# A change to a kernel

A Trainium2 kernel in raw Bass. Each change is traced through the code before it is run; then its result is given, and at the end why.

## The inputs

From the reference program:

~~~python
kernel_name = 'mk_xattn_ffn_d2_seqx_r4_9f5bfe'
~~~

The reference program's inputs, by name, type and shape:

~~~text
x: float32 [8, 256, 512]
ctx_2048: float32 [8, 256, 512]
mask_SxS2_bc0: bool [256, 256]
mask_BxS2_bk0: bool [8, 256]
L0_xattn_Wq: float32 [512, 512]
L0_xattn_bq: float32 [512]
L0_xattn_Wk: float32 [128, 512]
L0_xattn_bk: float32 [128]
L0_xattn_Wv: float32 [128, 512]
L0_xattn_bv: float32 [128]
L0_xattn_Wo: float32 [512, 512]
L0_xattn_bo: float32 [512]
L0_ffn_w1: float32 [1365, 512]
L0_ffn_w3: float32 [1365, 512]
L0_ffn_w2: float32 [512, 1365]
L1_ffn_router_w: float32 [32, 512]
L1_ffn_gate_w: float32 [32, 192, 512]
L1_ffn_up_w: float32 [32, 192, 512]
L1_ffn_down_w: float32 [32, 512, 192]
~~~

## The kernel

This version passes the check below. Parts that the changes do not touch are left out, as marked.

~~~python
from contextlib import ExitStack
import numpy as np
import concourse.bass as bass
from concourse import mybir
F32 = mybir.dt.float32
F16 = mybir.dt.float16
I32 = mybir.dt.int32
U32 = mybir.dt.uint32
U8 = mybir.dt.uint8
ALU = mybir.AluOpType
ACT = mybir.ActivationFunctionType
AX = mybir.AxisListType
P = 128
BATCH, SEQ, DM = 8, 256, 512
TOKENS = BATCH * SEQ
TT = SEQ // P
FT = DM // P
HEADS, GROUPS, HD = 32, 8, 16
HPG = HEADS // GROUPS
KVW = GROUPS * HD
HIDDEN = int(2 * DM * 4 / 3)
HT = -(-HIDDEN // P)
HPAD = HT * P
HPAIRS = -(-HT // 2)
EXPERTS, INTER, TOPK = 32, 192, 4
TILES = TOKENS // P
BS = 256
NBLK = TOKENS * TOPK // BS + EXPERTS - 1
SLOTS = NBLK * BS
EPS = 1e-5
MASKED = -60000.0
ZERO_RUN = 504
ZERO_RUNS = SLOTS * 2 * DM // (P * BATCH * ZERO_RUN)
ROW_PAD = 4 * HD
ROW_MAX = ROW_PAD + 1
ROWS_A = ROW_MAX
ROWS_B = ROW_MAX + 3
# ... lines 38 to 44 stand in the diff
    if isinstance(n, int):
        return view[n]
    names = " ".join("bcde"[:len(view.shape) - 2])
    return view[bass.ds(n, 1)].rearrange(f"o a {names} -> (o a) {names}")
def early(n):
    return isinstance(n, int) and n < 2
def pipeline(eng, first, second, third):
    first(0, 0)
    first(1, 1)
    second(0, 0)
    first(2, 0)
    second(1, 1)
    third(0, 0)
    with eng.Fori(1, NBLK // 2) as i:
        for u in range(2):
            n = 2 * i + u
            first(n + 1, 1 - u)
            second(n, u)
            third(n - 1, 1 - u)
    second(NBLK - 1, 0)
    third(NBLK - 2, 1)
    third(NBLK - 1, 0)
def build(nc, x_d, ctx_d, ctxT_d, mq_d, mk_d, pad_d, wq_d, bq_d, wk_d, bk_d, wv_d, bv_d, wo_d, bo_d,
          w1_d, w3_d, w2_d, rw_d, gu_d, da_d, db_d, out_d):
    def dram(name, shape, dt):
        return nc.dram_tensor(name, shape, dt, kind="Internal").ap()
    q_dram = dram("q_dram", (2, DM, SEQ), F16)
    k_dram = dram("k_dram", (2, KVW, SEQ), F16)
    m_dram = dram("m_dram", (3, TT * HEADS, P), F16)
    padbias_dram = dram("padbias_dram", (BATCH, SEQ), F16)
    x3_dram = dram("x3_dram", (TOKENS, DM), F32)
    xn_dram = dram("xn_dram", (TOKENS, 2 * DM), F16)
    slots_dram = dram("slots_dram", (SLOTS, 2 * DM), F16)
    y_dram = dram("y_dram", (SLOTS, DM), F32)
    eid_dram = dram("eid_dram", (P,), I32)
    ctx = ExitStack()
    with ctx:
        def sb(name, shape, dt, scope=ctx):
            return scope.enter_context(nc.sbuf_tensor(name, shape, dt))
        def sem(name):
            return ctx.enter_context(nc.semaphore(name))
        bank = ctx.enter_context(nc.psum_tensor("bank", [P, 8, 512], F32))
# ... lines 87 to 99 left out
def dense_layers(nc, dense, sb, sem, bank, ident, ident16, ones16, route_w, route_e,
# ... lines 101 to 105 left out
    wq16 = t("wq16", [P, 2, FT, DM], F16)
    wk16 = t("wk16", [P, 2, FT, KVW], F16)
    wv16 = t("wv16", [P, 2, FT, KVW], F16)
    wo16 = t("wo16", [P, 2, FT, DM], F16)
# ... lines 110 to 112 left out
    w2t = t("w2t", [P, HT, DM], F16)
# ... lines 114 to 123 left out
    with ExitStack() as prologue:
        prepare(nc, prologue, sb, sem, bank, ident, ident16, ones16, wq16, wk16, wv16, wo16, rw16, w1t, w3t,
# ... lines 126 to 131 left out
    xTf16 = t("xTf16", [P, 2, FT, SEQ], F16)
# ... lines 133 to 147 left out
    ctx16 = t("ctx16", [P, 2, TT, DM], F16)
    ctxT_kept = t("ctxT_kept", [P, 2, FT, SEQ], F16)
    res = t("res", [P, TT, DM], F32)
    xn = t("xn", [P, TT, DM], F32)
    xT16 = t("xT16", [P, 2, FT, SEQ], F16)
    xs16 = t("xs16", [P, TT, 2, DM], F16)
# ... lines 154 to 156 left out
    rstd = t("rstd", [P, TT], F32)
    nothing = t("nothing", [1, 3], F32)
    eps_col = t("eps_col", [P, TT], F32)
    probs = t("probs", [P, 8, 1024], F32)
    attn_raw = t("attn_raw", [P, 2, HPG, SEQ], F32)
    inv_sum = t("inv_sum", [P, 4, HPG, 4], F32)
    shared = t("shared", [P, 6, 1024], F32)
    tanh_a = shared[:, 0, :].rearrange("p (a n) -> p a n", a=2)
    gate_b = shared[:, 1, :].rearrange("p (a n) -> p a n", a=2)
    g32 = shared[:, 2, :].rearrange("p (a n) -> p a n", a=2)
    g16 = shared[:, 3:6, :].rearrange("p a n -> p (a n)").bitcast(F16).rearrange(
        "p (s h n) -> p s h n", s=2, h=2 * HPAIRS)
    e32 = shared[:, 0:2, :].rearrange("p a n -> p (a n)").rearrange("p (e n) -> p e n", e=FT)
    p32 = shared[:, 2:4, :].rearrange("p a n -> p (a n)").rearrange("p (e n) -> p e n", e=FT)
    p16 = shared[:, 4:6, :].rearrange("p a n -> p (a n)").bitcast(F16).rearrange(
        "p (s e n) -> p s e n", s=2, e=FT)
    ch_neg = t("ch_neg", [P, FT], F32)
    ch_bias = t("ch_bias", [P, FT], F32)
    ch_sum = t("ch_sum", [P, FT], F32)
    ch_inv = t("ch_inv", [P, FT], F32)
    lg_neg = t("lg_neg", [P, TT], F32)
    lg_exp = t("lg_exp", [P, TT, EXPERTS], F32)
    lg_sum = t("lg_sum", [P, TT], F32)
    lg_inv = t("lg_inv", [P, TT], F32)
    lg_prob = t("lg_prob", [P, TT, EXPERTS], F32)
    top8 = t("top8", [P, TT, 8], F32)
    idx8 = t("idx8", [P, TT, 8], U32)
    top_sum = t("top_sum", [P, TT], F32)
    top_inv = t("top_inv", [P, TT], F32)
    names = ("x_loaded ctx_loaded ctxT_loaded k_stored k_stacked q_stored q_stacked m_stored m_stacked "
             "x3_stored xn_stored zeroed ctxT_hi ctxT_lo ctx_hi ctx_lo f_stats f_rstd xf_ready f_transposed "
             "f_hi f_lo v_ready q_ready q_hi k_split v_placed q_split biased a_ready a_reduced "
             "m_turned m_split stats_ready rstd_ready xn_ready transposed hi_ready lo_ready "
             "b_ready exp_done pv_done raw_kept o_turned o_ready wo_ready x1_ready "
             "up1_ready up3_ready tanh_ready g_ready g_hi g_lo down_ready rows_hi rows_lo s_ready max_ready "
             "e_ready p_ready p_hi p_lo ch_ready x3_ready logits_ready lmax_ready lexp_ready "
             "front_step dve_step poolf_step pool_step ones_set").split()
    s = {n: sem(n) for n in names}
    S_SCALE = float(np.float32(1.0) / np.sqrt(np.float32(DM)))
# ... lines 196 to 209 stand in the diff
        def then(self, ins, alone=False):
            self.n += 1
            ins.then_inc(self.sem, 1)
            if alone:
                wait_apart(self.eng, self.sem, self.b * self.per + self.n)
            else:
                self.eng.wait_ge(self.sem, self.b * self.per + self.n)
        def end(self):
            assert self.n == self.per, self.n
    def wait_apart(dve, semaphore, value):
        dve.wait_ge(semaphore, value)
        dve.memset(nothing[:, 0:1], 0.0)
    def all_steps(eng, front, step):
        front(0)
        with eng.Fori(0, BATCH - 1) as b:
            step(b, True)
        step(BATCH - 1, False)
    block = dense.enter_context(nc.Block())
    @block.sync
    def _(sp):
        def sp_wait(semaphore, value):
            value = sp.snap(value)
            sp.wait_ge(s["ones_set"], 5)
            sp.wait_ge(semaphore, value)
        def rows(dram, b):
            return pick(dram.rearrange("(b t p) c -> b p t c", b=BATCH, p=P), b)
        def load_x(b):
            sp.dma_start(xin[:], pick(x_d, b).rearrange("(t p) d -> p t d", p=P)).then_inc(s["x_loaded"], 16)
        def load_ctx(b):
            sp.dma_start(ctx_raw[:], pick(ctx_d, b).rearrange("(t p) d -> p t d", p=P)).then_inc(s["ctx_loaded"], 16)
        def load_ctxT(b):
            sp.dma_start(ctxT_raw[:], pick(ctxT_d, b).rearrange("(t p) k -> p t k", p=P)
                         ).then_inc(s["ctxT_loaded"], 16)
        def stack_keys_queries(c):
            sp.wait_ge(s["k_split"], c + 1)
            for part in (HI, LO):
                sp.dma_start(k_dram[part], k16[:, part, :]).then_inc(s["k_stored"], 16)
            sp.wait_ge(s["k_stored"], c * 32 + 32)
            for i, part in enumerate((HI, LO, HI, LO)):
                sp.dma_start(k_stack[i * HD:(i + 1) * HD],
                             k_dram[part].rearrange("(g d) k -> d g k", d=HD)).then_inc(s["k_stacked"], 16)
# ... lines 251 to 254 left out
            for part in (HI, LO):
                sp.dma_start(q_dram[part].rearrange("(t p) q -> p t q", p=P),
                             q16[:, part]).then_inc(s["q_stored"], 16)
            sp.wait_ge(s["q_stored"], c * 32 + 32)
            for i, part in enumerate((HI, HI, LO, LO)):
                sp.dma_start(q_stack[i * HD:(i + 1) * HD],
                             q_dram[part].rearrange("(h d) q -> d h q", d=HD)).then_inc(s["q_stacked"], 16)
# ... lines 262 to 276 left out
        def step(b, front_too, load_next=True):
            c = b + 1
            if front_too:
                sp_wait(s["ctx_lo"], b + 1)
# ... lines 281 to 287 left out
            if front_too:
# ... lines 289 to 295 left out
            sp.wait_ge(s["rows_hi"], b * 4 + 4)
            sp.wait_ge(s["rows_lo"], b * 4 + 4)
            sp.dma_start(rows(xn_dram, b), xs16[:].rearrange("p t s d -> p t (s d)")).then_inc(s["xn_stored"], 16)
# ... lines 299 to 311 left out
    def _(pool):
        def context_low(c):
            pool.wait_ge(s["ctxT_hi"], c + 1)
            pool.tensor_tensor(ctxT16[:, LO], ctxT_raw[:], ctxT16[:, HI], ALU.subtract).then_inc(s["ctxT_lo"], 1)
# ... lines 316 to 327 left out
        def step(b, front_too):
# ... lines 329 to 333 left out
            if front_too:
# ... lines 335 to 337 left out
            pool.tensor_tensor(ctx16[:, LO], ctx_raw[:], ctx16[:, HI], ALU.subtract).then_inc(s["ctx_lo"], 1)
            inverse_deviation(LN2)
            if front_too:
                add_bias(b + 1)
            for hp in range(HPAIRS):
                w = pair_width(hp)
                pool.wait_ge(s["g_hi"], b * HPAIRS + hp + 1)
                pool.tensor_tensor(g16[:, LO, 2 * hp:2 * hp + w // SEQ, :].rearrange("p h n -> p (h n)"),
                                   g32[:, hp % 2, 0:w],
                                   g16[:, HI, 2 * hp:2 * hp + w // SEQ, :].rearrange("p h n -> p (h n)"),
                                   ALU.subtract).then_inc(s["g_lo"], 1)
            for ln in (LN3, LN4):
                inverse_deviation(ln)
                for tt in range(TT):
                    n = TT * (ln - LN3) + tt + 1
                    pool.wait_ge(s["rows_hi"], b * 4 + n)
                    pool.tensor_tensor(xs16[:, tt, LO], xn[:, tt], xs16[:, tt, HI],
                                       ALU.subtract).then_inc(s["rows_lo"], 1)
                if ln == LN3:
                    for et in range(FT):
                        pool.wait_ge(s["p_hi"], b * FT + et + 1)
                        pool.tensor_tensor(p16[:, LO, et], p32[:, et], p16[:, HI, et],
                                           ALU.subtract).then_inc(s["p_lo"], 1)
# ... lines 361 to 364 left out
    def _(act):
        def front_high(c):
            for i in range(2):
                act.wait_ge(s["f_transposed"], c * 2 + i + 1)
                act.copy(xTf16[:, HI, 2 * i:2 * i + 2, :].rearrange("p t n -> p (t n)"),
                         bank[:, 5 - i, :]).then_inc(s["f_hi"], 1)
        def queries_high(c, hts):
            for ht in hts:
                act.wait_ge(s["q_ready"], c * FT + ht // 2 * 2 + 2)
                act.activation(q16[:, HI, ht], bank[:, 5 - ht // 2, (ht % 2) * SEQ:(ht % 2 + 1) * SEQ],
                               ACT.Identity, bias=bq_col[:, ht:ht + 1]).then_inc(s["q_hi"], 1)
# ... lines 376 to 378 left out
        def step(b, front_too):
            def high_part(which, first_bank):
                for i in range(2):
                    act.wait_ge(s["transposed"], b * 6 + 2 * which + i + 1)
                    act.copy(xT16[:, HI, 2 * i:2 * i + 2, :].rearrange("p t n -> p (t n)"),
                             bank[:, first_bank + i, :]).then_inc(s["hi_ready"], 1)
# ... lines 385 to 395 left out
            if front_too:
                front_high(b + 1)
            high_part(T_ATTN_OUT, 6)
            if front_too:
                queries_high(b + 1, range(FT))
            high_part(T_FFN, 2)
            for hp in range(HPAIRS + 1):
                if hp < HPAIRS:
                    w = pair_width(hp)
                    act.wait_ge(s["up1_ready"], b * HPAIRS + hp + 1)
                    if hp >= 2:
                        act.wait_ge(s["g_ready"], b * HPAIRS + hp - 1)
                    act.activation(tanh_a[:, hp % 2, 0:w], bank[:, 2 * (hp % 2), 0:w], ACT.Tanh,
                                   scale=half_s1[:, 0:1]).then_inc(s["tanh_ready"], 1)
                if hp >= 1:
                    j = hp - 1
                    w = pair_width(j)
                    act.wait_ge(s["g_ready"], b * HPAIRS + j + 1)
                    act.copy(g16[:, HI, 2 * j:2 * j + w // SEQ, :].rearrange("p h n -> p (h n)"),
                             g32[:, j % 2, 0:w]).then_inc(s["g_hi"], 1)
            def rows_high(ln):
                for tt in range(TT):
                    act.wait_ge(s["xn_ready"], b * 6 + 2 * ln + tt + 1)
                    act.copy(xs16[:, tt, HI], xn[:, tt]).then_inc(s["rows_hi"], 1)
            act.wait_ge(s["xn_stored"], b * 16 + 16)
            rows_high(LN3)
            for et in range(FT):
                act.wait_ge(s["max_ready"], b * FT + et + 1)
                act.activation(e32[:, et], bank[:, et, :], ACT.Exp, bias=ch_bias[:, et:et + 1], scale=S_SCALE,
                               accum_out=ch_sum[:, et:et + 1]).then_inc(s["e_ready"], 1)
            for et in range(FT):
                act.wait_ge(s["p_ready"], b * FT + et + 1)
                act.copy(p16[:, HI, et], p32[:, et]).then_inc(s["p_hi"], 1)
            rows_high(LN4)
            high_part(T_ROUTER, 0)
            act.wait_ge(s["lmax_ready"], b + 1)
            for tt in range(TT):
                act.activation(lg_exp[:, tt], bank[:, 7, tt * EXPERTS:(tt + 1) * EXPERTS], ACT.Exp,
                               bias=lg_neg[:, tt:tt + 1],
                               accum_out=lg_sum[:, tt:tt + 1]).then_inc(s["lexp_ready"], 1)
# ... lines 436 to 444 stand in the diff
        def turn(src, banks, signal, before=()):
            for ft in range(FT):
                if ft == 2:
                    for semaphore, value in before:
                        pe.wait_ge(semaphore, value)
                for tt in range(TT):
                    last = pe.transpose(
                        bank[:, banks[ft // 2], (ft % 2) * SEQ + tt * P:(ft % 2) * SEQ + (tt + 1) * P],
                        src[:, tt, ft * P:(ft + 1) * P], ident[:])
                if ft % 2 == 1:
                    last.then_inc(s[signal], 1)
        def keys_values(c):
            pe.wait_ge(s["ctxT_hi"], c + 1)
            pe.wait_ge(s["ctxT_lo"], c + 1)
            three(bank[0:KVW, 4, 0:SEQ], lambda p, i: wk16[:, p, i, :], lambda p, i: ctxT16[:, p, i, :],
                  FT)
            for kt in range(TT):
                last = three(bank[:, 4, SEQ + kt * KVW:SEQ + (kt + 1) * KVW],
                             lambda p, i: ctxT16[:, p, i, kt * P:(kt + 1) * P],
                             lambda p, i: wv16[:, p, i, :], FT)
            last.then_inc(s["v_ready"], 1)
        def turn_front(c):
# ... lines 467 to 477 stand in the diff
        def scores_a(c, units):
            for u in units:
                g, half, qt = u // 4, u // 2 % 2, u % 2
                if u >= 2:
                    pe.wait_ge(s["a_reduced"], c * UNITS_A + u - 1)
                out = bank[:, 6 + u % 2, :]
                pe.matmul(out.rearrange("p (a n) -> p a n", a=2), ident16[:],
                          mask_q[:, qt, :].unsqueeze(1).to_broadcast([P, 2, SEQ]), start=True, stop=True)
                for r in range(2):
                    h = HPG * g + 2 * half + r
                    last = pe.matmul(out[:, r * SEQ:(r + 1) * SEQ],
                                     q_stack[0:ROWS_A, h, qt * P:(qt + 1) * P],
                                     k_stack[0:ROWS_A, g, :], start=False, stop=True,
                                     skip_group_check=True)
                last.then_inc(s["a_ready"], 1)
        def turn_maxima(c):
            pe.wait_ge(s["a_reduced"], c * UNITS_A + UNITS_A)
            pe.transpose(bank[:, 6, 0:P], neg_max[:].rearrange("p t h -> p (t h)"),
                         ident[:]).then_inc(s["m_turned"], 1)
        def front(c):
            keys_values(c)
            turn_front(c)
            queries(c, range(FT))
            stacked(c)
            scores_a(c, range(UNITS_A))
            turn_maxima(c)
        def step(b, front_too):
            c = b + 1
            def scores_b(u):
                gg, kt, j = u // 8, u // 4 % 2, u % 4
                g = 4 * gg + j
                if u >= 3:
                    pe.wait_ge(s["exp_done"], b * UNITS_B + u - 2)
                for half in range(2):
                    out = bank[:, 2 * (u % 3) + half, :]
                    pe.matmul(out.rearrange("p (a n) -> p a n", a=2), ident16[:],
                              mask_k[:, kt, :].unsqueeze(1).to_broadcast([P, 2, SEQ]), start=True, stop=True)
                    h = HPG * g + 2 * half
                    last = pe.matmul(out, k_stack[0:ROWS_B, g, kt * P:(kt + 1) * P],
                                     q_stack[0:ROWS_B, h:h + 2, :].rearrange("k h q -> k (h q)"),
                                     start=False, stop=True, skip_group_check=True)
                last.then_inc(s["b_ready"], 1)
            def pv(quartet):
                gg, kt = quartet // 2, quartet % 2
                pe.wait_ge(s["exp_done"], b * UNITS_B + 4 * quartet + 4)
                if quartet == 2:
                    pe.wait_ge(s["raw_kept"], b * 2 + 1)
                for half in range(2):
                    for j in range(4):
                        last = pe.matmul(bank[32 * j:32 * j + 32, 6 + half, :], v_ones[:, kt, 4 * gg + j, :],
                                         probs[:, 4 * (quartet % 2) + j, half * 512:(half + 1) * 512],
                                         start=(kt == 0), stop=(kt == TT - 1), tile_position=(0, 32 * j))
                last.then_inc(s["pv_done"], 1)
            pe.wait_ge(s["m_stacked"], b * 32 + 32)
            for u in range(UNITS_B):
                scores_b(u)
                if u in (6, 10, 14):
                    pv((u - 6) // 4)
            pv(3)
            if front_too:
                keys_values(c)
            pe.wait_ge(s["raw_kept"], b * 2 + 2)
            for qt in range(TT):
                for gg in range(2):
                    for r in range(HPG):
                        last = pe.transpose(bank[:, 2 * qt + gg, r * P:(r + 1) * P],
                                            attn_raw[:, gg, r, qt * P:(qt + 1) * P], ident[:])
                    last.then_inc(s["o_turned"], 1)
            if front_too:
                turn_front(c)
            pe.wait_ge(s["o_ready"], b * 4 + 4)
# ... lines 549 to 608 stand in the diff
            for tt in range(TT):
                last = three(bank[:, 7, tt * EXPERTS:(tt + 1) * EXPERTS],
                             lambda p, i: xT16[:, p, i, tt * P:(tt + 1) * P], lambda p, i: rw16[:, p, i, :], FT)
            last.then_inc(s["logits_ready"], 1)
        all_steps(pe, front, step)
    @block.vector
    def _(dve):
        def context_high(c):
            dve.wait_ge(s["ctxT_loaded"], c * 16 + 16)
            dve.tensor_copy(ctxT16[:, HI], ctxT_raw[:]).then_inc(s["ctxT_hi"], 1)
        def front_norm(c, steps):
            dve.wait_ge(s["x_loaded"], c * 16 + 16)
            for tt in range(TT):
                ins = dve.bn_stats(statsf[:, tt], xin[:, tt])
            steps.then(ins, alone=True)
            for tt in range(TT):
                ins = dve.bn_aggr(momentsf[:, tt], statsf[:, tt])
            ins.then_inc(s["f_stats"], 1)
            dve.wait_ge(s["f_rstd"], c + 1)
            for tt in range(TT):
                dve.tensor_scalar(xnf[:, tt], xin[:, tt], momentsf[:, tt, 0:1], rstdf[:, tt:tt + 1],
                                  ALU.subtract, ALU.mult).then_inc(s["xf_ready"], 1)
        def place_keys_values(c, steps):
            dve.wait_ge(s["v_ready"], c + 1)
            steps.then(dve.tensor_scalar(k16[:, HI], bank[0:KVW, 4, 0:SEQ], bk_col[:, 0:1], None, ALU.add))
            dve.scalar_tensor_tensor(out=k16[:, LO], in0=bank[0:KVW, 4, 0:SEQ], scalar=bk_col[:, 0:1],
                                     in1=k16[:, HI], op0=ALU.add, op1=ALU.subtract).then_inc(s["k_split"], 1)
            for kt in range(TT):
                ins = dve.tensor_tensor(v_ones[:, kt, :, 0:HD],
                                        bank[:, 4, SEQ + kt * KVW:SEQ + (kt + 1) * KVW].rearrange(
                                            "p (g d) -> p g d", d=HD),
                                        bv_row[:].rearrange("p (g d) -> p g d", d=HD), ALU.add)
            ins.then_inc(s["v_placed"], 1)
        def front_low(c):
            for i in range(2):
                dve.wait_ge(s["f_hi"], c * 2 + i + 1)
                dve.tensor_tensor(xTf16[:, LO, 2 * i:2 * i + 2, :].rearrange("p t n -> p (t n)"),
                                  bank[:, 5 - i, :],
                                  xTf16[:, HI, 2 * i:2 * i + 2, :].rearrange("p t n -> p (t n)"),
                                  ALU.subtract).then_inc(s["f_lo"], 1)
        def queries_low(c, hts):
            for ht in hts:
                dve.wait_ge(s["q_hi"], c * FT + ht // 2 * 2 + 2)
                dve.scalar_tensor_tensor(out=q16[:, LO, ht],
                                         in0=bank[:, 5 - ht // 2, (ht % 2) * SEQ:(ht % 2 + 1) * SEQ],
                                         scalar=bq_col[:, ht:ht + 1], in1=q16[:, HI, ht], op0=ALU.add,
                                         op1=ALU.subtract).then_inc(s["q_split"], 1)
        def reduce_a(c, units):
            for u in units:
                g, half, qt = u // 4, u // 2 % 2, u % 2
                h = HPG * g + 2 * half
                dve.wait_ge(s["a_ready"], c * UNITS_A + u + 1)
                dve.tensor_reduce(neg_max[:, qt, h:h + 2], bank[:, 6 + u % 2, :].rearrange("p (r n) -> p r n", r=2),
                                  AX.X, ALU.max, negate=True).then_inc(s["a_reduced"], 1)
# ... lines 663 to 669 left out
        def front(c):
# ... lines 671 to 676 left out
            reduce_a(c, range(UNITS_A))
            split_maxima(c, steps)
            steps.end()
        def step(b, front_too):
# ... lines 681 to 695 left out
                                      ALU.subtract, ALU.mult).then_inc(s["xn_ready"], 1)
            def low_part(which, first_bank):
                for i in range(2):
                    dve.wait_ge(s["hi_ready"], b * 6 + 2 * which + i + 1)
                    dve.tensor_tensor(xT16[:, LO, 2 * i:2 * i + 2, :].rearrange("p t n -> p (t n)"),
                                      bank[:, first_bank + i, :],
                                      xT16[:, HI, 2 * i:2 * i + 2, :].rearrange("p t n -> p (t n)"),
                                      ALU.subtract).then_inc(s["lo_ready"], 1)
            steps.then(dve.tensor_copy(ctxT_kept[:], ctxT16[:]))
            if front_too:
                context_high(c)
            dve.wait_ge(s["ctx_loaded"], b * 16 + 16)
            dve.tensor_copy(ctx16[:, HI], ctx_raw[:]).then_inc(s["ctx_hi"], 1)
            if front_too:
                front_norm(c, front_steps)
                place_keys_values(c, front_steps)
            for i in range(4):
                qt, gg = i // 2, i % 2
                dve.wait_ge(s["o_turned"], b * 4 + i + 1)
                ps = bank[:, i, :].rearrange("p (r j e) -> p r j e", r=HPG, j=4)
                steps.then(dve.reciprocal(inv_sum[:, i], ps[:, :, :, HD]))
                dve.tensor_tensor(xn[:, qt, gg * SEQ:(gg + 1) * SEQ].rearrange("p (j r d) -> p r j d", j=4, r=HPG),
                                  ps[:, :, :, 0:HD],
                                  inv_sum[:, i].unsqueeze(3).to_broadcast([P, HPG, 4, HD]),
                                  ALU.mult).then_inc(s["o_ready"], 1)
            if front_too:
                front_low(c)
            low_part(T_ATTN_OUT, 6)
            if front_too:
                queries_low(c, (0, 1))
            dve.wait_ge(s["biased"], b + 1)
            dve.wait_ge(s["x3_stored"], b * 16 + 16)
            for tt in range(TT):
                dve.wait_ge(s["wo_ready"], b * 2 + tt + 1)
                dve.tensor_tensor(res[:, tt], bank[:, tt, :], xres[:, tt], ALU.add).then_inc(s["x1_ready"], 1)
            dve.wait_ge(s["x1_ready"], b * 2 + 2)
            layer_norm(LN2)
            if front_too:
                queries_low(c, (2, 3))
# ... lines 735 to 742 stand in the diff
                                                    scalar=1.0, in1=bank[:, 2 * (hp % 2) + 1, 0:w], op0=ALU.add,
                                                    op1=ALU.mult))
                if hp >= 2:
                    dve.wait_ge(s["g_lo"], b * HPAIRS + hp - 1)
                dve.scalar_tensor_tensor(out=g32[:, hp % 2, 0:w], in0=gate_b[:, hp % 2, 0:w], scalar=G_SCALE,
# ... lines 748 to 756 stand in the diff
                                               in1=res[:, tt], op0=ALU.mult, op1=ALU.add)
            steps.then(ins)
            layer_norm(LN3, fill=(lambda: reduce_a(c, A_AFTER_DOWN[:2])) if front_too else None)
            if front_too:
                reduce_a(c, A_AFTER_DOWN[2:])
            for et in range(FT):
                dve.wait_ge(s["s_ready"], b * FT + et + 1)
                steps.then(dve.tensor_reduce(ch_neg[:, et:et + 1], bank[:, et, :], AX.X, ALU.max, negate=True))
                dve.tensor_scalar(ch_bias[:, et:et + 1], ch_neg[:, et:et + 1], S_SCALE, None,
                                  ALU.mult).then_inc(s["max_ready"], 1)
            if front_too:
                reduce_a(c, A_AFTER_S[:2])
            for et in range(FT):
                dve.wait_ge(s["e_ready"], b * FT + et + 1)
                steps.then(dve.reciprocal(ch_inv[:, et:et + 1], ch_sum[:, et:et + 1]))
                dve.tensor_scalar(p32[:, et], e32[:, et], ch_inv[:, et:et + 1], P_SCALE, ALU.mult,
                                  ALU.mult).then_inc(s["p_ready"], 1)
            if front_too:
                reduce_a(c, A_AFTER_S[2:])
                split_maxima(c, front_steps)
                front_steps.end()
            for tt in range(TT):
                dve.wait_ge(s["ch_ready"], b * 2 + tt + 1)
                dve.scalar_tensor_tensor(out=res[:, tt], in0=bank[:, 4 + tt, :], scalar=1.0 / P_SCALE,
                                         in1=res[:, tt], op0=ALU.mult, op1=ALU.add).then_inc(s["x3_ready"], 1)
            dve.wait_ge(s["x3_ready"], b * 2 + 2)
            layer_norm(LN4)
            low_part(T_ROUTER, 0)
            dve.wait_ge(s["logits_ready"], b + 1)
            dve.tensor_reduce(lg_neg[:], bank[:, 7, 0:TT * EXPERTS].rearrange("p (t e) -> p t e", t=TT), AX.X,
                              ALU.max, negate=True).then_inc(s["lmax_ready"], 1)
            dve.wait_ge(s["lexp_ready"], b * 2 + 2)
            steps.then(dve.reciprocal(lg_inv[:], lg_sum[:]))
            for tt in range(TT):
                ins = dve.tensor_scalar(lg_prob[:, tt], lg_exp[:, tt], lg_inv[:, tt:tt + 1], None, ALU.mult)
            steps.then(ins, alone=True)
            for tt in range(TT):
                ins = dve.max(top8[:, tt], lg_prob[:, tt])
            steps.then(ins, alone=True)
# ... lines 796 to 813 left out
def prepare(nc, scope, sb, sem, bank, ident, ident16, ones16, wq16, wk16, wv16, wo16, rw16, w1t, w3t, w2t,
# ... lines 815 to 819 left out
    split = [(wk_d, wk16, KVW), (wv_d, wv16, KVW), (wq_d, wq16, DM), (wo_d, wo16, DM), (rw_d, rw16, EXPERTS)]
    raw = [t(f"raw{i}", [P, FT, n], F32) for i, (_, _, n) in enumerate(split)]
    w1_raw = t("w1_raw", [P, FT, HIDDEN], F32)
    w3_raw = t("w3_raw", [P, FT, HIDDEN], F32)
    w2_raw = t("w2_raw", [P, HT, DM], F32)
    below = t("below", [P, HT * DM], F16)
# ... lines 826 to 840 left out
    TAIL = HIDDEN - (HT - 1) * P
    with nc.Block() as block:
        @block.sync
        def _(sp):
            sp.wait_ge(w2_zeroed, 1)
            sp.dma_start(w2_raw[:, 0:HT - 1, :],
                         w2_d[0:(HT - 1) * P].rearrange("(t p) d -> p t d", p=P)).then_inc(ternary_loaded[2], 16)
            sp.dma_start(w2_raw[0:TAIL, HT - 1, :], w2_d[(HT - 1) * P:HIDDEN]).then_inc(ternary_loaded[2], 16)
# ... lines 849 to 853 left out
        def _(act):
            act.dma_start(w1_raw[:], w1_d).then_inc(ternary_loaded[0], 16)
            for i, (src, _, _) in enumerate(split):
                act.dma_start(raw[i][:], src).then_inc(ws_loaded, 16)
            act.wait_ge(ws_loaded, 16 * len(split))
            for i, (_, dst, _) in enumerate(split):
                act.copy(dst[:, HI], raw[i][:]).then_inc(w_hi, 1)
        @block.gpsimd
        def _(pool):
# ... lines 863 to 877 left out
            for i, (_, dst, _) in enumerate(split):
                pool.wait_ge(w_hi, i + 1)
                pool.tensor_tensor(dst[:, LO], raw[i][:], dst[:, HI], ALU.subtract)
# ... lines 881 to 885 left out
        def _(dve):
# ... lines 887 to 891 left out
            step(dve.memset(w2_raw[64:P, HT - 1, :], 0.0))
            dve.memset(w2_raw[0:64, HT - 1, :], 0.0).then_inc(w2_zeroed, 1)
# ... lines 894 to 918 left out
            for i, (w, dst) in enumerate(((flat[0], w1t[:, :, 0:HIDDEN]), (flat[1], w3t[:, :, 0:HIDDEN]),
# ... lines 920 to 925 left out
def expert_layer(nc, scope, sb, sem, bank, ident16, ones16, route_w, route_e, gu_d, da_d, db_d, x3_dram,
# ... lines 927 to 934 left out
    before = t("before", [P, P], F16)
# ... lines 936 to 1023 left out
    def _(pool):
# ... lines 1025 to 1043 left out
        def split_down(n, u):
            if not (isinstance(n, int) and n >= NBLK - 2):
                pool.wait_ge(s["dn_hi"], n + 3)
                pool.tensor_tensor(dn16[:, u, LO], dn_raw[:, u], dn16[:, u, HI], ALU.subtract).then_inc(s["dn_lo"], 1)
        def split_h(n, u):
            pool.wait_ge(s["h_hi"], n + 1)
            pool.tensor_tensor(h16[:, u, LO], h32[:, u], h16[:, u, HI], ALU.subtract).then_inc(s["h_lo"], 1)
# ... lines 1051 to 1062 left out
    def _(act):
        def split(n, u):
# ... lines 1065 to 1067 left out
            act.copy(gu16[:, u, HI], gu_raw[:, u]).then_inc(s["gu_hi"], 1)
            act.wait_ge(s["x_turned"], n * 2 + 1)
            act.copy(xgT[:, u, HI].rearrange("p t n -> p (t n)"), bank[:, 0, :].bitcast(F16)).then_inc(s["xT_hi"], 1)
        def gate(n, u):
# ... lines 1072 to 1075 left out
            act.copy(h16[:, u, HI], h32[:, u]).then_inc(s["h_hi"], 1)
# ... lines 1077 to 1086 left out
    def _(pe):
# ... lines 1088 to 1094 left out
        for tile in range(TILES):
            last = pe.matmul(bank[0:EXPERTS, 1, 0:1], member[:, tile, :], ones16[:, 0:1], start=(tile == 0),
                             stop=(tile == TILES - 1))
        last.then_inc(s["counted"], 1)
# ... lines 1099 to 1101 left out
        def turn(n, u):
# ... lines 1103 to 1106 left out
            for part in (HI, LO):
                for ft in range(FT):
                    for tt in range(TT):
                        last = pe.transpose(bank[:, part, :].bitcast(F16)[:, ft * BS + tt * P:ft * BS + (tt + 1) * P],
                                            xg[:, u, tt, part * DM + ft * P:part * DM + (ft + 1) * P], ident16[:])
                last.then_inc(s["x_turned"], 1)
        def gate_up(n, u):
# ... lines 1114 to 1118 left out
            for m, out in enumerate((bank[:, 2 + 2 * u, 0:BS], bank[:, 2 + 2 * u, BS:2 * BS], bank[:, 3 + 2 * u, 0:BS])):
                for ft in range(FT):
                    for j, (lp, rp) in enumerate(PASSES):
                        last = pe.matmul(out, gu16[:, u, lp, ft, m * P:(m + 1) * P], xgT[:, u, rp, ft, :],
                                         start=(ft == 0 and j == 0), stop=(ft == FT - 1 and j == 2))
            last.then_inc(s["gate_ready"], 1)
        def down(n, u):
# ... lines 1126 to 1130 left out
            for tt in range(TT):
                for kt in range(2):
                    for j, (lp, rp) in enumerate(PASSES):
                        last = pe.matmul(bank[:, 6 + tt, :], h16[:, u, lp, kt * BS + tt * P:kt * BS + (tt + 1) * P],
                                         dn16[:, u, rp, kt, :], start=(kt == 0 and j == 0), stop=(kt == 1 and j == 2))
                last.then_inc(s["y_ready"], 1)
# ... lines 1137 to 1139 left out
    def _(dve):
# ... lines 1141 to 1176 left out
        def split_down(u):
            dve.tensor_copy(dn16[:, u, HI], dn_raw[:, u]).then_inc(s["dn_hi"], 1)
        def split(n, u):
            dve.wait_ge(s["gu_hi"], n + 1)
            dve.tensor_tensor(gu16[:, u, LO], gu_raw[:, u], gu16[:, u, HI], ALU.subtract).then_inc(s["gu_lo"], 1)
            dve.wait_ge(s["x_turned"], n * 2 + 2)
            dve.tensor_copy(xgT[:, u, LO].rearrange("p t n -> p (t n)"), bank[:, 1, :].bitcast(F16)).then_inc(s["xT_lo"], 1)
# ... lines 1184 to 1208 left out
def kernel(x, ctx_2048, mask_SxS2_bc0, mask_BxS2_bk0, L0_xattn_Wq, L0_xattn_bq, L0_xattn_Wk, L0_xattn_bk,
# ... lines 1210 to 1248 left out
    for name, a in arrays.items():
# ... lines 1250 to 1256 left out
~~~

## The check

Each version is built for the chip and then run in the instruction-level simulator with its race detector on. The run must end, and the outputs must be finite and agree with the reference within bounds. A version can fail by a data race, a semaphore race, a deadlock, NaN or inf, wrong values, a read of memory that it has not written, or a refusal by the build. The simulator fills memory that was never written with NaN and refuses most reads of bytes that still belong to an earlier tile.

## Change 1, to the kernel above

~~~diff
--- before.py
+++ after.py
@@ -38,7 +38,8 @@
 G_SCALE = 1.0 / 64.0
 P_SCALE = 256.0
 HI, LO = 0, 1
-PASSES = ((HI, HI), (HI, LO), (LO, HI))
+PASSES = ((HI, HI), (LO, HI), (HI, LO))
+LEFT_LOW_LAST = ((HI, HI), (HI, LO), (LO, HI))
 def pair_width(hp):
     return min(2, HT - 2 * hp) * SEQ
 def pick(view, n):
@@ -196,14 +197,13 @@
     LN2, LN3, LN4 = range(3)
     T_ATTN_OUT, T_FFN, T_ROUTER = range(3)
     UNITS_B, UNITS_A = 16, 32
-    A_IN_FFN = {2: (2, 2), 3: (2, 2), 4: (3, 3), 5: (3, 3)}
-    A_BEFORE_DOWN, A_AFTER_DOWN, A_AFTER_S = range(20, 24), range(24, 28), range(28, 32)
+    A_IN_UP = {2: (1, 1, 1, 1), 3: (1, 1, 1, 1), 4: (1, 1, 2, 1), 5: (1, 2)}
+    A_IN_DOWN, A_AFTER_DOWN, A_AFTER_S = range(16, 24), range(24, 28), range(28, 32)
     DVE_FRONT_STEPS, DVE_BACK_STEPS, POOL_BACK_STEPS = 5, 28, 3
-    def a_in_ffn(hp, place):
-        first = sum(sum(n) for h, n in A_IN_FFN.items() if h < hp)
-        here = A_IN_FFN.get(hp, (0, 0))
-        first += here[0] * place
-        return range(first, first + here[place])
+    def a_in_up(hp, product):
+        here = A_IN_UP.get(hp, (0, 0, 0, 0))
+        first = sum(sum(n) for h, n in A_IN_UP.items() if h < hp) + sum(here[:product])
+        return range(first, first + here[product])
     class Chain:
         def __init__(self, eng, sem_, per, b):
             self.eng, self.sem, self.per, self.b, self.n = eng, sem_, per, b, 0
@@ -436,9 +436,10 @@
         all_steps(act, front, step)
     @block.tensor
     def _(pe):
-        def three(out, left, right, n):
-            for i in range(n):
-                for j, (lp, rp) in enumerate(PASSES):
+        def three(out, left, right, n, passes=(0, 1, 2), order=PASSES):
+            for j in passes:
+                lp, rp = order[j]
+                for i in range(n):
                     last = pe.matmul(out, left(lp, i), right(rp, i), start=(i == 0 and j == 0),
                                      stop=(i == n - 1 and j == 2))
             return last
@@ -467,11 +468,13 @@
             pe.wait_ge(s["xf_ready"], c * 2 + 2)
             turn(xnf, (5, 4), "f_transposed", before=((s["k_split"], c + 1), (s["v_placed"], c + 1)))
         def queries(c, hts):
-            pe.wait_ge(s["f_lo"], c * 2 + 2)
+            pe.wait_ge(s["f_hi"], c * 2 + 2)
             for ht in hts:
-                three(bank[:, 5 - ht // 2, (ht % 2) * SEQ:(ht % 2 + 1) * SEQ],
-                      lambda p, i: wq16[:, p, i, ht * P:(ht + 1) * P],
-                      lambda p, i: xTf16[:, p, i, :], FT).then_inc(s["q_ready"], 1)
+                operands = (bank[:, 5 - ht // 2, (ht % 2) * SEQ:(ht % 2 + 1) * SEQ],
+                            lambda p, i: wq16[:, p, i, ht * P:(ht + 1) * P], lambda p, i: xTf16[:, p, i, :], FT)
+                three(*operands, passes=(0, 1))
+                pe.wait_ge(s["f_lo"], c * 2 + 2)
+                three(*operands, passes=(2,)).then_inc(s["q_ready"], 1)
         def stacked(c):
             pe.wait_ge(s["k_stacked"], c * 80 + 80)
             pe.wait_ge(s["q_stacked"], c * 64 + 64)
@@ -549,60 +552,83 @@
             turn(xn, (6, 7), "transposed")
             if front_too:
                 queries(c, (0, 1))
-            pe.wait_ge(s["lo_ready"], b * 6 + 2)
-            for tt in range(TT):
-                three(bank[:, tt, :], lambda p, i: xT16[:, p, i, tt * P:(tt + 1) * P],
-                      lambda p, i: wo16[:, p, i, :], FT).then_inc(s["wo_ready"], 1)
+            pe.wait_ge(s["hi_ready"], b * 6 + 2)
+            for passes in ((0, 1), (2,)):
+                if passes == (2,):
+                    pe.wait_ge(s["lo_ready"], b * 6 + 2)
+                for tt in range(TT):
+                    last = three(bank[:, tt, :], lambda p, i: xT16[:, p, i, tt * P:(tt + 1) * P],
+                                 lambda p, i: wo16[:, p, i, :], FT, passes, LEFT_LOW_LAST)
+                    if passes == (2,):
+                        last.then_inc(s["wo_ready"], 1)
             if front_too:
                 queries(c, (2, 3))
             pe.wait_ge(s["xn_ready"], b * 6 + 2)
             turn(xn, (2, 3), "transposed")
-            pe.wait_ge(s["lo_ready"], b * 6 + 4)
+            pe.wait_ge(s["hi_ready"], b * 6 + 4)
             for hp in range(HPAIRS):
                 if hp >= 2:
                     pe.wait_ge(s["g_ready"], b * HPAIRS + hp - 1)
                 if hp == 2 and front_too:
                     stacked(c)
                 for which, (w, signal) in enumerate(((w1t, "up1_ready"), (w3t, "up3_ready"))):
-                    for a in range(pair_width(hp) // SEQ):
+                    alike = pair_width(hp) // SEQ
+                    for a in range(alike):
                         h0 = (2 * hp + a) * P
-                        for ft in range(FT):
-                            for part in (HI, LO):
+                        for part in (HI, LO):
+                            if hp == 0 and part == LO:
+                                pe.wait_ge(s["lo_ready"], b * 6 + 4)
+                            for ft in range(FT):
                                 last = pe.matmul(bank[:, 2 * (hp % 2) + which, a * SEQ:(a + 1) * SEQ],
                                                  w[:, ft, h0:h0 + P], xT16[:, part, ft, :],
                                                  start=(ft == 0 and part == HI), stop=(ft == FT - 1 and part == LO))
-                    last.then_inc(s[signal], 1)
-                    if front_too:
-                        scores_a(c, a_in_ffn(hp, which))
-            if front_too:
-                scores_a(c, A_BEFORE_DOWN)
-            pe.wait_ge(s["g_lo"], b * HPAIRS + HPAIRS)
-            for tt in range(TT):
-                for ht in range(HT):
-                    for part in (HI, LO):
+                        if a == alike - 1:
+                            last.then_inc(s[signal], 1)
+                        if front_too:
+                            scores_a(c, a_in_up(hp, which * alike + a))
+            for part, ready in ((HI, "g_hi"), (LO, "g_lo")):
+                for tt in range(TT):
+                    for ht in range(HT):
+                        if tt == 0:
+                            pe.wait_ge(s[ready], b * HPAIRS + ht // 2 + 1)
                         last = pe.matmul(bank[:, 4 + tt, :], g16[:, part, ht, tt * P:(tt + 1) * P], w2t[:, ht, :],
                                          start=(ht == 0 and part == HI), stop=(ht == HT - 1 and part == LO))
-                last.then_inc(s["down_ready"], 1)
+                        if part == LO and ht == HT - 1:
+                            last.then_inc(s["down_ready"], 1)
+                        if front_too and ht in (4, 9):
+                            first = A_IN_DOWN[4 * part + 2 * tt + ht // 5]
+                            scores_a(c, range(first, first + 1))
             if front_too:
                 scores_a(c, A_AFTER_DOWN)
+            pe.wait_ge(s["ctx_lo"], b + 1)
+            for tt in range(TT):
+                pe.wait_ge(s["rows_hi"], b * 4 + tt + 1)
+                for et in range(FT):
+                    for part in (HI, LO):
+                        pe.matmul(bank[:, et, :], ctx16[:, part, tt, et * P:(et + 1) * P], xs16[:, tt, HI, :],
+                                  start=(tt == 0 and part == HI), stop=False)
             pe.wait_ge(s["rows_lo"], b * 4 + 2)
-            pe.wait_ge(s["ctx_lo"], b + 1)
             for et in range(FT):
-                three(bank[:, et, :], lambda p, i: ctx16[:, p, i, et * P:(et + 1) * P],
-                      lambda p, i: xs16[:, i, p, :], TT).then_inc(s["s_ready"], 1)
+                for tt in range(TT):
+                    last = pe.matmul(bank[:, et, :], ctx16[:, HI, tt, et * P:(et + 1) * P], xs16[:, tt, LO, :],
+                                     start=False, stop=(tt == TT - 1))
+                last.then_inc(s["s_ready"], 1)
             if front_too:
                 scores_a(c, A_AFTER_S)
             for et in range(FT):
-                pe.wait_ge(s["p_lo"], b * FT + et + 1)
+                pe.wait_ge(s["p_hi"], b * FT + et + 1)
                 for tt in range(TT):
-                    for j, (lp, rp) in enumerate(PASSES):
-                        last = pe.matmul(bank[:, 4 + tt, :], ctxT_kept[:, lp, et, tt * P:(tt + 1) * P],
-                                         p16[:, rp, et, :], start=(et == 0 and j == 0),
-                                         stop=(et == FT - 1 and j == 2))
-                    if et == FT - 1:
-                        last.then_inc(s["ch_ready"], 1)
-                if et == 1 and front_too:
-                    turn_maxima(c)
+                    for part in (HI, LO):
+                        pe.matmul(bank[:, 4 + tt, :], ctxT_kept[:, part, et, tt * P:(tt + 1) * P],
+                                  p16[:, HI, et, :], start=(et == 0 and part == HI), stop=False)
+            if front_too:
+                turn_maxima(c)
+            pe.wait_ge(s["p_lo"], b * FT + FT)
+            for tt in range(TT):
+                for et in range(FT):
+                    last = pe.matmul(bank[:, 4 + tt, :], ctxT_kept[:, HI, et, tt * P:(tt + 1) * P],
+                                     p16[:, LO, et, :], start=False, stop=(et == FT - 1))
+                last.then_inc(s["ch_ready"], 1)
             pe.wait_ge(s["xn_ready"], b * 6 + 6)
             turn(xn, (0, 1), "transposed")
             pe.wait_ge(s["lo_ready"], b * 6 + 6)
@@ -735,8 +761,10 @@
             low_part(T_FFN, 2)
             for hp in range(HPAIRS):
                 w = pair_width(hp)
+                products = 2 * w // SEQ
                 if front_too:
-                    reduce_a(c, a_in_ffn(hp, 0))
+                    for product in range(products - 1):
+                        reduce_a(c, a_in_up(hp, product))
                 dve.wait_ge(s["tanh_ready"], b * HPAIRS + hp + 1)
                 dve.wait_ge(s["up3_ready"], b * HPAIRS + hp + 1)
                 steps.then(dve.scalar_tensor_tensor(out=gate_b[:, hp % 2, 0:w], in0=tanh_a[:, hp % 2, 0:w],
@@ -748,9 +776,9 @@
                                          in1=bank[:, 2 * (hp % 2), 0:w], op0=ALU.mult,
                                          op1=ALU.mult).then_inc(s["g_ready"], 1)
                 if front_too:
-                    reduce_a(c, a_in_ffn(hp, 1))
-            if front_too:
-                reduce_a(c, A_BEFORE_DOWN)
+                    reduce_a(c, a_in_up(hp, products - 1))
+            if front_too:
+                reduce_a(c, A_IN_DOWN)
             for tt in range(TT):
                 dve.wait_ge(s["down_ready"], b * 2 + tt + 1)
                 ins = dve.scalar_tensor_tensor(out=res[:, tt], in0=bank[:, 4 + tt, :], scalar=ffn_scale[:, 0:1],
~~~

### Trace

1. Inventory of the diff, in order.
 - `PASSES` is reordered to (HI,HI),(LO,HI),(HI,LO), and `LEFT_LOW_LAST` keeps the old order.
 - `A_IN_UP`, `A_IN_DOWN` and `a_in_up` replace the old schedule of `scores_a` units (banks 6, 7; `a_ready`, `a_reduced`).
 - `three` puts the pass loop outside and takes `passes` and `order`.
 - `queries` waits for `f_hi`, runs passes 0 and 1, then waits for `f_lo` (banks 5, 4; `xTf16`).
 - The wo product starts on `hi_ready` (banks 0, 1).
 - The up products start on `hi_ready`, with `lo_ready` awaited at hp 0 (banks 0 to 3).
 - The down product runs part outermost, on `g_hi` then `g_lo` (banks 4, 5).
 - The S product (banks 0 to 3) and the channel product (banks 4, 5) run their right-HI operands first, and `turn_maxima` moves.
 - DVE `reduce_a` calls follow the new schedule.

2. `PASSES` and `three`. For n=4, j=0,i=0 starts and j=2,i=3 stops: 12 matmuls, one start, one stop. The new order needs right LO only in pass 2; `LEFT_LOW_LAST` needs left LO only in pass 2. In the expert layer `gate_up` and `down` loop over all three passes and merely sum in another order. Their waits are in lines left out and precede the whole loops. `keys_values` calls with the default passes, so its three regions in bank 4 are completed one after another. The Trainium skill says a start clears the bits of the whole bank, not the data, so a completed neighbour keeps its value. Closed.

3. Unit counts. HIDDEN=1365, HT=11, HPAIRS=6, and hp 5 is one tile wide. `A_IN_UP` sums to 4+4+5+3=16, so `A_IN_DOWN`=16..23 continues it. At hp 2 the PE issues units 0,1,2,3; unit 3 waits for `a_reduced` c*32+2. DVE reduces 0,1,2 before its `tanh_ready` wait and 3 after `g_ready`, so this proceeds. At hp 4 products 0..3 give 8, 9, (10,11), 12; DVE reduces 8..11 before gating. At hp 5 `products`=2: unit 13 comes before and 14,15 after. Does down deadlock? Its hooks are ht 4 and 9, giving indices 0,1 (tt 0), 2,3 (tt 1), 4..7 for LO. Unit 16 needs count 15, reached after DVE's last `g_ready`. DVE reduces through 23 before `down_ready`, and PE issues 23 at ht 9, before ht 10. No cycle.

4. `queries`, the removed wait. `turn(xnf, (5, 4), "f_transposed", ...)` writes ft 0,1 into bank 5 and ft 2,3 into bank 4. ACT does `act.copy(xTf16[:, HI, ...], bank[:, 5 - i, :])` and raises `f_hi`. DVE in `front_low` does `dve.wait_ge(s["f_hi"], c * 2 + i + 1)` and then a `tensor_tensor` whose in0 is `bank[:, 5 - i, :]`, raising `f_lo`. So bank 5 has two readers, ACT and DVE. The new PE code waits `f_hi` >= c*2+2, then runs `three(*operands, passes=(0, 1))` with out `bank[:, 5 - ht // 2, ...]`. For ht=0 that is bank 5, columns 0..255. The `f_lo` wait comes only after these eight matmuls.

5. Does anything else put the DVE read of bank 5 before the PE write? Take front(0): `f_transposed`=2, ACT copies bank 5 (`f_hi`=1), then bank 4 (`f_hi`=2). At 1 DVE may begin subtracting from bank 5; at 2 PE may begin writing bank 5. PE's waits after `turn_front` and up to that matmul are `f_hi` alone, in `front`: `keys_values(c)`, `turn_front(c)`, `queries(c, range(FT))`. `f_hi` is raised by ACT copies whose only printed wait is `f_transposed`; no DVE progress in `front_low` feeds either. Nothing orders the pair, whatever DVE lines 671 to 676 hold around the call.

6. The same place in a middle step, b=3, c=4. PE waits `o_ready` 16, turns `xn` into banks 6, 7, then waits `f_hi` 10. DVE raises `o_ready` 16 before `front_low(c)`, so that wait gives no cover. DVE's bank 5 read needs `f_hi` 9. Again the read and PE's write are concurrent. The bytes overlap too: columns 0..255 of bank 5 are read as transposed values and overwritten with query sums. Were the write to win, `xTf16` LO would be wrong. The Trainium skill's PSUM page also makes TensorE write against VectorE read of one bank and quadrant a collision. By contrast bank 4 is safe: ht=2 follows the `f_lo` c*2+2 wait of ht=0.

7. Does the wo product have the same flaw? Its transposes lie in banks 6, 7 and its outputs in 0, 1, whose old readers finished by `o_ready` b*4+4. DVE's low part reads 6, 7, which `scores_a` next touches at hp 2, after `lo_ready` b*6+4. Sound.

8. Up products: transposes sit in banks 2, 3. hp 0 writes banks 0, 1 and waits `lo_ready` b*6+4 before its LO part, so hp 1 reaches 2, 3 after DVE has read them. Banks 0, 1 were read for `res` before `xn_ready` b*6+2. Sound.

9. Down, S and channel. Down reads g16 HI for ht 0,1 at `g_hi` b*6+1 and ht 10 at b*6+6; LO likewise with `g_lo`. Banks 4 and 5 hold separate groups, so a start in one leaves the other. S starts on `ctx_lo` and `rows_hi` b*4+1, later than the `down_ready` and `res` reads; its LO operand waits `rows_lo` b*4+2. Channel passes wait `p_hi` per et and `p_lo` b*4+4. `turn_maxima` needs 32 reductions, and units 28..31 are issued earlier on PE; DVE reduces 30, 31 after its fourth `p_ready`. No stall.

10. Weighing. The one fault is the early write of bank 5 in `queries`, with a remaining DVE reader and no ordering path. It appears already in front(0), before any batch step, and does not depend on timing to be unordered. Wrong values would be only a consequence. The forecast is a data race reported on PSUM bank 5, between the PE query matmul and the DVE `front_low` subtraction.

Verdict before the run: it fails with a data race (chance of passing: 4 in 100).

### Result

The version failed with a data race.

~~~text
PsumBankConflict: PSUM bank conflict (core 0): PE WRITE(bank) and the earlier DVE READ(bank) both use PSUM bank 5, partitions 0-31, and nothing orders them: the earlier instruction is DVE instruction #47 and engine PE is only synchronized with DVE instructions through #46.
Prior Instruction I-2497 : DVE TensorTensor wait:S[f_hi]>=1 out=[dt.float16@xTf16_set+1024:[[2048, 128], [1, 512]]] in=[dt.float32@bank_set+2560:[[4096, 128], [1, 512]], dt.float16@xTf16_set:[[2048, 128], [1, 512]]] op=AluOpType.subtract  update:S[f_lo]++1
Current Instruction I-866 :  PE Matmult wait:S[f_hi]>=2 out=[dt.float32@bank_set+2560:[[4096, 128], [1, 256]]] in=[dt.float16@xTf16_set:[[2048, 128], [1, 256]], dt.float16@wq16_set:[[4096, 128], [1, 128]]] start_tensor_calc=True stop_tensor_calc=False tile_size=(128, 128) tile_position=(0, 0) 
~~~

## Trying a fix

Steps 4 to 6 found this: PE matmul I-866, past `f_hi` >= 2, writes bank 5, while DVE subtraction I-2497 (#47), needing `f_hi` >= 1, reads it; PE is synchronized through #46 only. The first query matmul needs `f_lo` c * 2 + 1, which I-2497 raises.

~~~diff
--- before.py
+++ after.py
@@ -470,4 +470,5 @@
         def queries(c, hts):
             pe.wait_ge(s["f_hi"], c * 2 + 2)
+            pe.wait_ge(s["f_lo"], c * 2 + 1)
             for ht in hts:
                 operands = (bank[:, 5 - ht // 2, (ht % 2) * SEQ:(ht % 2 + 1) * SEQ],
~~~

The first `f_lo` increment of the round comes from the DVE read of bank 5, so the query write follows it; bank 4 keeps the later wait for c * 2 + 2. DVE needs only `f_hi` to get there, so no cycle arises, and the passes without `xTf16` LO may still run before the second increment. The printed wo, up, down, S and channel products show no like gap. A fault that the first one hid, or one resting on left-out lines, is the remaining risk. Chance of passing: 90 in 100.

The patched version passed the check.

The run confirms that the one added wait closes the bank 5 conflict and that no second fault lay behind it in the simulator; the patched version was not run on a chip. The patch cures the fault. It gives up one overlap: the high passes of ht 0 no longer run beside the DVE subtraction from bank 5. They may still run beside the one from bank 4, so the split of passes in `queries` stays.

## Why change 1 failed

A TensorE write must be ordered behind every earlier read by another engine of the same PSUM bank and 32-partition quadrant. The rule comes from the message, and the PSUM page of the Trainium skill supports it. In the original kernel, `pe.wait_ge(s["f_lo"], c * 2 + 2)` before the first query matmul gave that order. A chip would be exposed too: overlapping accesses raise `PSUM_COLLISION`, and an early write would also destroy the values that DVE still has to read (not run).

The trace in hindsight. The forecast was right. Steps 4 and 5 decided it, and they hold; the instance in `front(0)` is enough for the failure. Step 5 leaves DVE lines out of view, but the `front_low` body and the PE waits it uses are printed. The pass of the patched version shows that the simulator finds no fault in the rest of the change, including the wo, up, down, S and channel products of steps 7 to 9 and the unit schedule of step 3. The step 6 instance is the same fault in the loop and was not reported separately; the same added wait covers it.

To carry over. When a matmul product is started on an earlier semaphore because its first passes need only the high operand, check also who still reads the PSUM bank it writes: the dropped wait may have guarded the output bank as well as the low operand.
